# A change to a kernel

A Trainium2 kernel in Tile. Each change is traced through the code before it is run; then its result is given, and at the end why.

## The inputs

From the reference program:

~~~python
kernel_name = 'mk_adj_seq_d4_adj_256_b119c5'
~~~

The reference program's inputs, by name, type and shape:

~~~text
x: float32 [3327, 256]
adj: int32 [3327, 3327]
L0_gnn_Wt: float32 [64, 256]
L0_gnn_bt: float32 [64]
L0_gnn_Wa: float32 [1, 64]
L0_gnn_ba: float32 [1]
L0_gnn_Wp: float32 [256, 64]
L0_gnn_bp: float32 [256]
L0_gnn_gamma: float32 [256]
L0_gnn_beta: float32 [256]
L1_gnn_w_qkv: float32 [256, 768]
L1_gnn_w_proj: float32 [256, 256]
L1_gnn_b_proj: float32 [256]
L1_gnn_w1: float32 [256, 1024]
L1_gnn_b1: float32 [1024]
L1_gnn_w2: float32 [1024, 256]
L1_gnn_b2: float32 [256]
L1_gnn_g1: float32 [256]
L1_gnn_be1: float32 [256]
L1_gnn_g2: float32 [256]
L1_gnn_be2: float32 [256]
L2_gnn_w_qkv: float32 [256, 768]
L2_gnn_w_proj: float32 [256, 256]
L2_gnn_b_proj: float32 [256]
L2_gnn_w1: float32 [256, 1024]
L2_gnn_b1: float32 [1024]
L2_gnn_w2: float32 [1024, 256]
L2_gnn_b2: float32 [256]
L2_gnn_g1: float32 [256]
L2_gnn_be1: float32 [256]
L2_gnn_g2: float32 [256]
L2_gnn_be2: float32 [256]
L3_gnn_w_qkv: float32 [256, 768]
L3_gnn_w_proj: float32 [256, 256]
L3_gnn_b_proj: float32 [256]
L3_gnn_w1: float32 [256, 1024]
L3_gnn_b1: float32 [1024]
L3_gnn_w2: float32 [1024, 256]
L3_gnn_b2: float32 [256]
L3_gnn_g1: float32 [256]
L3_gnn_be1: float32 [256]
L3_gnn_g2: float32 [256]
L3_gnn_be2: float32 [256]
~~~

## The kernel

This version passes the check below. Parts that the changes do not touch are left out, as marked.

~~~python
from contextlib import ExitStack
import concourse.bass as bass
import concourse.tile as tile
from concourse import mybir
from concourse.masks import make_identity
from concourse._compat import with_exitstack
FP = mybir.dt.float32
BF = mybir.dt.bfloat16
I32 = mybir.dt.int32
AF = mybir.ActivationFunctionType
ALU = mybir.AluOpType
AX = mybir.AxisListType
PSUM = bass.MemoryType.PSUM
DRAM = bass.MemoryType.DRAM
P = 128
N = 3327
D = 256
HEADS = 8
HD = D // HEADS
FF = 1024
H0 = 64
LAYERS = (1, 2, 3)
EPS = 1e-5
NEG0 = -9000000000000000.0
DROP = -1e30
NONE_LEFT = -5e29
NB = (N + P - 1) // P
ROWS = [min(P, N - i * P) for i in range(NB)]
GROUPS = [list(range(g, min(g + 4, NB))) for g in range(0, NB, 4)]
# ... lines 30 to 37 stand in the diff
    ps_big = ctx.enter_context(tc.tile_pool(name="ps_big", bufs=2, space=PSUM))
    ps_tr = ctx.enter_context(tc.tile_pool(name="ps_tr", bufs=2, space=PSUM))
    ps_acc = ctx.enter_context(tc.tile_pool(name="ps_acc", bufs=2, space=PSUM))
    small = ctx.enter_context(tc.tile_pool(name="small", bufs=4))
    ident = const.tile([P, P], FP, name="ident")
    make_identity(nc, ident)
    ident_bf = const.tile([P, P], BF, name="ident_bf")
    nc.vector.tensor_copy(ident_bf, ident)
    ones = const.tile([P, P], FP, name="ones")
    nc.vector.memset(ones, 1.0)
    mhalf = const.tile([P, 4], FP, name="mhalf")
    nc.vector.memset(mhalf, -0.5)
    x_sb = const.tile([P, NB, D], FP, name="x_sb")
    nc.vector.memset(x_sb[96:P, NB - 1, :], 0.0)
    mask_dr = [dram.tile([ROWS[i], N], BF, name=f"mask{i}") for i in range(NB)]
    def rsigma(mv, n, name):
        r = small.tile([P, 4], FP, tag="rsig", name=f"rsig_{name}")
        nc.gpsimd.tensor_scalar(r[:, :n], mv[:, :n, 1], EPS, None, ALU.add)
        nc.gpsimd.tensor_tensor(r[:, :n], r[:, :n], mhalf[:, :n], ALU.pow)
        return r
    def moments(views, name):
        mv = small.tile([P, 4, 2], FP, tag="mv", name=f"mv_{name}")
        for j, v in enumerate(views):
            st = small.tile([P, 6], FP, tag="st", name=f"st_{name}_{j}")
            nc.vector.bn_stats(st, v)
            nc.vector.bn_aggr(mv[:, j, :], st)
        return mv, rsigma(mv, len(views), name)
    with tc.tile_pool(name="l0", bufs=1) as l0, tc.tile_pool(name="l0w", bufs=2) as l0w:
        wt_raw = l0.tile([H0, D], FP, name="wt_raw")
        nc.sync.dma_start(wt_raw, ins["L0_gnn_Wt"])
        wp_raw = l0.tile([P, 2, H0], FP, name="wp_raw")
        nc.sync.dma_start(wp_raw, ins["L0_gnn_Wp"].rearrange("(c p) h -> p c h", p=P))
        row = l0.tile([1, 3 * D + 2 * H0 + 1], FP, name="row")
        at = {}
        o = 0
        for name, n in (("gamma", D), ("beta", D), ("bp", D), ("bt", H0), ("Wa", H0), ("ba", 1)):
            src = ins[f"L0_gnn_{name}"]
            nc.sync.dma_start(row[:, o:o + n], src if len(src.shape) == 2 else src[None, :])
            at[name] = row[:, o:o + n]
            o += n
        for i in range(NB):
            nc.sync.dma_start(x_sb[:ROWS[i], i, :], ins["x"][i * P:i * P + ROWS[i], :])
        wtT = l0.tile([P, 2, H0], FP, name="wtT")
        wpT = l0.tile([H0, D], FP, name="wpT")
        pt = ps_tr.tile([P, TB, P], FP, tag="tr", name="pt_w")
        for c in range(2):
            nc.tensor.transpose(pt[:, c, :H0], wt_raw[:, c * P:(c + 1) * P], ident[:H0, :H0])
            nc.tensor.transpose(pt[:H0, 2 + c, :], wp_raw[:, c, :], ident)
        nc.vector.tensor_copy(wtT, pt[:, 0:2, :H0])
        nc.vector.tensor_copy(wpT.rearrange("h (c p) -> h c p", p=P), pt[:H0, 2:4, :])
        def over_partitions(name, n):
            t = l0.tile([P, n], FP, name=f"b_{name}")
            ps = ps_acc.tile([P, D], FP, tag="acc", name=f"pb_{name}")
            nc.tensor.matmul(ps[:, :n], ones[0:1, :], at[name], start=True, stop=True)
            nc.scalar.copy(t, ps[:, :n])
            return t
        gam_b = over_partitions("gamma", D)
        bet_b = over_partitions("beta", D)
        wa_b = over_partitions("Wa", H0)
        ba_b = over_partitions("ba", 1)
        h_sb = l0.tile([P, NB, H0 + 1], FP, name="h_sb")
        nc.vector.memset(h_sb, 1.0)
        for blocks in GROUPS:
            g = blocks[0]
            gr = sum(ROWS[i] for i in blocks)
            pb = ps_big.tile([P, 2, 512], FP, tag="big", name=f"px_{g}")
            for j, i in enumerate(blocks):
                for c in range(2):
                    nc.tensor.transpose(pb[:, c, j * P:j * P + ROWS[i]],
                                        x_sb[:ROWS[i], i, c * P:(c + 1) * P],
                                        ident[:ROWS[i], :ROWS[i]])
            xT = l0w.tile([P, 2, 512], FP, tag="xT", name=f"xT_{g}")
# ... lines 110 to 112 left out
                ps = ps_acc.tile([P, D], FP, tag="acc", name=f"ph_{i}")
# ... lines 114 to 116 left out
                nc.tensor.matmul(ps[:r, :H0], ones[0:1, :r], at["bt"], start=False, stop=True)
                nc.scalar.copy(h_sb[:r, i, :H0], ps[:r, :H0])
        ph = ps_acc.tile([P, D], FP, tag="acc", name="phsum")
# ... lines 120 to 123 left out
        hsum = l0.tile([P, H0], FP, name="hsum")
        nc.scalar.copy(hsum, ph[:, :H0])
        big = [P, NB, H0]
        t3 = l0.tile(big, FP, name="t3")
# ... lines 128 to 132 left out
        acc = l0.tile([P, NB, H0 + 1], FP, name="acc0")
# ... lines 134 to 136 left out
            a32 = l0w.tile([P, N], I32, tag="a32", name=f"a32_{i}")
            nc.sync.dma_start(a32[:r], ins["adj"][i * P:i * P + r, :])
            abf = l0w.tile([P, N], BF, tag="abf", name=f"abf_{i}")
# ... lines 140 to 143 left out
            pa = ps_acc.tile([P, D], FP, tag="acc", name=f"pa_{i}")
# ... lines 145 to 147 left out
                aT = l0w.tile([P, 8, P], FP, tag="aT", bufs=3, name=f"aT_{i}_{k0}")
# ... lines 149 to 160 left out
        def sv(name):
            return l0.tile([P, NB], FP, name=name)
        deg = acc[:, :, H0]
        non, ga, fa, m1, m0, tt = (sv(n) for n in ("non", "ga", "fa", "m1", "m0", "tt"))
# ... lines 165 to 173 left out
        mx = sv("mx")
# ... lines 175 to 186 left out
        nb = l0.tile(big, FP, name="nb")
# ... lines 188 to 195 left out
            nT = l0w.tile([H0, P], FP, tag="nT", name=f"nT_{i}")
            nc.scalar.copy(nT[:, :r], pt[:H0, 0, :r])
            ps = ps_acc.tile([P, D], FP, tag="acc", name=f"pp_{i}")
            nc.tensor.matmul(ps[:r], nT[:, :r], wpT, start=True, stop=False)
            nc.tensor.matmul(ps[:r], ones[0:1, :r], at["bp"], start=False, stop=True)
# ... lines 201 to 205 left out
    keep = ctx.enter_context(tc.tile_pool(name="keep", bufs=1))
    wts = ctx.enter_context(tc.tile_pool(name="wts", bufs=1))
    mkp = ctx.enter_context(tc.tile_pool(name="mkp", bufs=2))
    scp = ctx.enter_context(tc.tile_pool(name="scp", bufs=2))
    ptp = ctx.enter_context(tc.tile_pool(name="ptp", bufs=4))
    work = ctx.enter_context(tc.tile_pool(name="work", bufs=2))
# ... lines 212 to 216 left out
        def get(name):
            return ins[f"L{L}_gnn_{name}"]
        cols = work.tile([16, P], FP, tag="cols", name=f"cols_{L}")
# ... lines 220 to 228 left out
        pt = ps_tr.tile([P, TB, P], FP, tag="tr", name=f"ptc_{L}")
        nc.tensor.transpose(pt[:, 0, :16], cols, ident[:16, :16])
        pv = wts.tile([P, 16], FP, tag="pv", name=f"pv_{L}")
# ... lines 232 to 235 left out
    def norm_T(dst, src_ps, gain, shift, n):
        for c in range(2):
            nc.scalar.activation(dst[:, c, :n], src_ps[:, c, :n], AF.Identity,
                                 bias=shift[:, c:c + 1], scale=gain[:, c:c + 1])
# ... lines 240 to 242 left out
        gr = sum(ROWS[i] for i in blocks)
        mv, rs = moments([x_sb[:, i, :] for i in blocks], f"{L}_{g}")
        pb = ps_big.tile([P, 2, 512], FP, tag="big", name=f"pn_{L}_{g}")
        for j, i in enumerate(blocks):
            xn = work.tile([P, D], FP, tag="xn", name=f"xn_{L}_{i}")
# ... lines 248 to 252 left out
        hT = work.tile([P, 2, 512], FP, tag="hT", name=f"hT_{L}_{g}")
        norm_T(hT, pb, w["g1"], w["be1"], gr)
        for which, dst in ((0, qT), (1, kT)):
            pq = ps_big.tile([P, 2, 512], FP, tag="big", name=f"pq_{L}_{g}_{which}")
# ... lines 257 to 259 left out
                    nc.tensor.matmul(pq[:, m, :gr], w["w_qkv"][:, c, o:o + P], hT[:, c, :gr],
                                     start=(c == 0), stop=(c == 1))
# ... lines 262 to 267 left out
            pv = ps_acc.tile([P, D], FP, tag="acc", name=f"pv_{L}_{i}")
            for c in range(2):
                nc.tensor.matmul(pv[:r], hT[:, c, j * P:j * P + r], w["w_qkv"][:, c, 2 * D:],
                                 start=(c == 0), stop=(c == 1))
            nc.scalar.copy(v_sb[:r, i, :], pv[:r])
    class Block:
        def __init__(self, L, w, i):
            self.L, self.w, self.i, self.r = L, w, i, ROWS[i]
            self.id = f"{L}_{i}"
            self.S = {}
            self.mask = mkp.tile([P, N], BF, tag="mask", name=f"mask_{self.id}")
            nc.sync.dma_start(self.mask[:self.r], mask_dr[i])
            self.nmax = small.tile([P, HEADS], FP, tag="nmax", name=f"nmax_{self.id}")
            self.den = small.tile([P, HEADS], FP, tag="den", name=f"den_{self.id}")
# ... lines 282 to 284 left out
            S = self.S[h] = scp.tile([P, N], FP, tag="S", name=f"S_{self.id}_{h}")
            part = small.tile([P, len(SCH)], FP, tag="part", name=f"part_{self.id}_{h}")
            for n, (c0, cw) in enumerate(SCH):
                pb = ps_big.tile([P, 2, 512], FP, tag="big", name=f"ps_{self.id}_{h}_{n}")
# ... lines 289 to 305 left out
                self.acc = ps_acc.tile([P, D], FP, tag="acc", name=f"pav_{self.id}")
# ... lines 307 to 332 left out
        def project(self):
# ... lines 334 to 347 left out
            oT = work.tile([P, 2, P], FP, tag="oT", name=f"oT_{self.id}")
            nc.vector.tensor_copy(oT[:, :, :r], pt[:, 0:2, :r])
            ps = ps_acc.tile([P, D], FP, tag="acc", name=f"ppr_{self.id}")
            for c in range(2):
                nc.tensor.matmul(ps[:r], oT[:, c, :r], w["w_proj"][:, c, :],
                                 start=(c == 0), stop=False)
            nc.tensor.matmul(ps[:r], ones[0:1, :r], w["b_proj"], start=False, stop=True)
            xi = x_sb[:r, self.i, :]
            nc.vector.tensor_add(xi, xi, ps[:r])
        def norm(self):
            r = self.r
            xi = x_sb[:, self.i, :]
            mv, rs = moments([xi], f"f{self.id}")
            xn = work.tile([P, D], FP, tag="xn", name=f"xf_{self.id}")
            nc.vector.tensor_scalar(xn, xi, mv[:, 0, 0:1], rs[:, 0:1], ALU.subtract, ALU.mult)
            pt = ps_tr.tile([P, TB, P], FP, tag="tr", name=f"ptf_{self.id}")
            for c in range(2):
                nc.tensor.transpose(pt[:, c, :r], xn[:r, c * P:(c + 1) * P], ident[:r, :r])
            self.fT = work.tile([P, 2, P], FP, tag="fT", name=f"fT_{self.id}")
            norm_T(self.fT, pt, self.w["g2"], self.w["be2"], r)
        def up(self):
            r, w = self.r, self.w
            pb = ps_big.tile([P, 2, 512], FP, tag="big", name=f"pu_{self.id}")
            pb = pb.rearrange("p a (b c) -> p (a b) c", c=P)
            for f in range(FF // P):
                for c in range(2):
                    nc.tensor.matmul(pb[:, f, :r], w["w1"][:, c, f * P:(f + 1) * P],
                                     self.fT[:, c, :r], start=(c == 0), stop=(c == 1))
            self.gT = work.tile([P, FF // P, P], FP, tag="gT", name=f"gT_{self.id}")
            for f in range(FF // P):
                nc.scalar.activation(self.gT[:, f, :r], pb[:, f, :r], AF.Gelu_apprx_tanh,
                                     bias=w["b1"][:, f:f + 1])
        def down(self):
            r, w, i = self.r, self.w, self.i
            ps = ps_acc.tile([P, D], FP, tag="acc", name=f"pd_{self.id}")
            for f in range(FF // P):
                nc.tensor.matmul(ps[:r], self.gT[:, f, :r], w["w2"][:, f, :],
                                 start=(f == 0), stop=False)
            nc.tensor.matmul(ps[:r], ones[0:1, :r], w["b2"], start=False, stop=True)
            xi = x_sb[:r, i, :]
            nc.vector.tensor_add(xi, xi, ps[:r])
            if self.L == LAYERS[-1]:
                nc.sync.dma_start(out[i * P:i * P + r, :], xi)
    for L in LAYERS:
        w = load_weights(L)
        for blocks in GROUPS:
            qkv(L, w, blocks)
        late = []
        before = None
        for i in range(NB):
            b = Block(L, w, i)
            for h in range(HEADS):
                scores = b.scores(h)
                if before is not None:
                    pb, ph = before
                    next(scores)
                    next(scores)
                    for _ in pb.values(ph):
                        next(scores, None)
                    if late:
                        late.pop(0)()
                    if ph == HEADS - 1:
                        late = pb.rest()
                for _ in scores:
                    pass
                before = (b, h)
        b, h = before
        for _ in b.values(h):
# ... lines 416 to 421 stand in the diff
def kernel(**inputs):
    import numpy as _np
    import concourse.bacc as _bacc
    import concourse.tile as _tile
    from concourse import mybir as _mybir
    from concourse.bass_utils import run_bass_kernel_spmd as _run
    nc = _bacc.Bacc("TRN2", target_bir_lowering=False, num_devices=1)
    arrays, ins = {}, {}
    for name in _INS:
        a = _np.ascontiguousarray(inputs[name])
        arrays[f"in_{name}_dram"] = a
        ins[name] = nc.dram_tensor(f"in_{name}_dram", a.shape, _mybir.dt.from_np(a.dtype), kind="ExternalInput").ap()
    out = nc.dram_tensor("out_0_dram", (N, D), _mybir.dt.float32, kind="ExternalOutput").ap()
    with _tile.TileContext(nc) as tc:
        kernel_body(tc, ins, out)
    r = _run(nc, [arrays], core_ids=[0])
    return r.results[0]["out_0_dram"]
~~~

## The check

Each version is built for the chip and then run in the instruction-level simulator with its race detector on. The run must end, and the outputs must be finite and agree with the reference within bounds. A version can fail by a data race, a semaphore race, a deadlock, NaN or inf, wrong values, a read of memory that it has not written, or a refusal by the build. The simulator fills memory that was never written with NaN and refuses most reads of bytes that still belong to an earlier tile. Tile gives a tile its slot at its first write; tiles of one tag take their slots in the order in which the code first writes them, while other ready work may be reordered; a deadlock over slots is found when the kernel is built.

## Change 1, to the kernel above

~~~diff
--- before.py
+++ after.py
@@ -30,8 +30,20 @@
 SW = 1024
 SCH = [(c, min(SW, N - c)) for c in range(0, N, SW)]
 TB = 4
+U32 = mybir.dt.uint32
+CAPS = [40, 24, 22, 21, 20, 20, 19, 19, 18, 18, 17, 17, 17,
+        16, 16, 15, 15, 15, 14, 14, 13, 13, 12, 12, 11, 10]
+LMAX = CAPS[0]
+NSEG = 16
+SEG = NB * P // NSEG
+PADDED = NB * P
+KVW = {1: 528, 2: 512, 3: 512}
+T1W = 2 * D + LMAX
+GS = 4
+NBUF = 11
+CB = 2
 @with_exitstack
-def kernel_body(ctx: ExitStack, tc: tile.TileContext, ins, out: bass.AP):
+def general_path(ctx: ExitStack, tc: tile.TileContext, ins, out: bass.AP):
     nc = tc.nc
     const = ctx.enter_context(tc.tile_pool(name="const", bufs=1))
     dram = ctx.enter_context(tc.tile_pool(name="dram", bufs=1, space=DRAM))
@@ -416,6 +428,653 @@
             pass
         for f in b.rest():
             f()
+@with_exitstack
+def kernel_body(ctx: ExitStack, tc: tile.TileContext, ins, out: bass.AP):
+    nc = tc.nc
+    keep = ctx.enter_context(tc.tile_pool(name="s_keep", bufs=1))
+    dram = ctx.enter_context(tc.tile_pool(name="s_dram", bufs=1, space=DRAM))
+    flag = keep.tile([1, 1], I32, name="flag")
+    with ExitStack() as inner:
+        sparse_path(inner, tc, ins, out, dram, flag)
+    unfit = nc.values_load(flag[0:1, 0:1])
+    with tc.If(unfit > 0):
+        general_path(tc, ins, out)
+def sparse_path(ctx, tc, ins, out, dram, flag):
+    nc = tc.nc
+    const = ctx.enter_context(tc.tile_pool(name="s_const", bufs=1))
+    small = ctx.enter_context(tc.tile_pool(name="s_small", bufs=4))
+    ident = const.tile([P, P], FP, name="s_ident")
+    make_identity(nc, ident)
+    ident_bf = const.tile([P, P], BF, name="s_ident_bf")
+    nc.vector.tensor_copy(ident_bf, ident)
+    ones = const.tile([P, P], FP, name="s_ones")
+    nc.vector.memset(ones, 1.0)
+    ones_bf = const.tile([P, P], BF, name="s_ones_bf")
+    nc.vector.memset(ones_bf, 1.0)
+    perm = const.tile([P, NB], I32, name="perm")
+    rank = const.tile([P, NB], FP, name="rank")
+    t1 = dram.tile([PADDED, T1W], FP, name="t1")
+    kv = {1: dram.tile([PADDED + 1, KVW[1]], FP, name="kv1"),
+          2: dram.tile([PADDED, KVW[2]], FP, name="kv2"),
+          3: dram.tile([PADDED, KVW[3]], FP, name="kv3")}
+    def rsqrt(var, n, name):
+        ve, y, u, t = (small.tile([P, 4], FP, tag="rq" + k, name=f"rq{k}_{name}")[:, :n]
+                       for k in "vyut")
+        nc.vector.tensor_scalar(ve, var, EPS, None, ALU.add)
+        nc.vector.tensor_scalar(u.bitcast(I32), ve.bitcast(I32), 1, None, ALU.logical_shift_right)
+        nc.vector.tensor_scalar(y.bitcast(I32), u.bitcast(I32), -1.0, float(0x5f3759df),
+                                ALU.mult, ALU.add)
+        nc.vector.tensor_mul(u, y, y)
+        nc.vector.tensor_mul(u, u, ve)
+        nc.vector.scalar_tensor_tensor(t, u, -10.0 / 3.0, u, ALU.add, ALU.mult)
+        nc.vector.tensor_scalar(t, t, 0.375, 1.875, ALU.mult, ALU.add)
+        nc.vector.tensor_mul(y, y, t)
+        return y
+    def moments(views, name):
+        n = len(views)
+        mv = small.tile([P, 4, 2], FP, tag="mv", name=f"mv_{name}")
+        for j, v in enumerate(views):
+            st = small.tile([P, 6], FP, tag="st", name=f"st_{name}_{j}")
+            nc.vector.bn_stats(st, v)
+            nc.vector.bn_aggr(mv[:, j, :], st)
+        return mv, rsqrt(mv[:, :n, 1], n, name)
+    def norm_T(dst, views, gain, shift, pools, name):
+        ps, work = pools
+        n = len(views)
+        mv, rs = moments(views, name)
+        pb = ps(name)
+        for j, v in enumerate(views):
+            xn = work.tile([P, D], FP, tag="xn", name=f"xn_{name}_{j}")
+            nc.vector.tensor_scalar(xn, v, mv[:, j, 0:1], rs[:, j:j + 1],
+                                    ALU.subtract, ALU.mult)
+            for c in range(2):
+                nc.tensor.transpose(pb[:, c, j * P:(j + 1) * P], xn[:, c * P:(c + 1) * P], ident)
+        for c in range(2):
+            nc.scalar.activation(dst[:, c, :n * P], pb[:, c, :n * P], AF.Identity,
+                                 bias=shift[:, c:c + 1], scale=gain[:, c:c + 1])
+    def get(L, name):
+        return ins[f"L{L}_gnn_{name}"]
+    def gains(L, names, pool, ps, tag):
+        cols = pool.tile([16, P], FP, tag="cols" + tag, name=f"cols{tag}_{L}")
+        o, at = 0, {}
+        for name in names:
+            n = get(L, name).shape[0] // P
+            nc.sync.dma_start(cols[o:o + n, :], get(L, name).rearrange("(c p) -> c p", p=P))
+            at[name] = (o, n)
+            o += n
+        pt = ps(f"ptc{tag}_{L}")
+        nc.tensor.transpose(pt[:, 0, :o], cols[:o, :], ident[:o, :o])
+        pv = pool.tile([P, 16], FP, tag="pv" + tag, name=f"pv{tag}_{L}")
+        nc.scalar.copy(pv[:, :o], pt[:, 0, :o])
+        return {k: pv[:, a:a + n] for k, (a, n) in at.items()}
+    def load_qkv(L, pool, ps):
+        w = pool.tile([P, 2, 3 * D], FP, tag="w_qkv", name=f"s_w_qkv_{L}")
+        nc.sync.dma_start(w, get(L, "w_qkv").rearrange("(c p) n -> p c n", p=P))
+        return {"w_qkv": w, **gains(L, ("g1", "be1"), pool, ps, "a")}
+    with tc.tile_pool(name="a", bufs=1) as a, tc.tile_pool(name="aw", bufs=2) as aw, \
+            tc.tile_pool(name="a_ps", bufs=3, space=PSUM) as a_ps, \
+            tc.tile_pool(name="a_acc", bufs=1, space=PSUM) as a_acc:
+        def big(name):
+            return a_ps.tile([P, 2, 512], FP, tag="big", name=name)
+        seg_i = a.tile([P, SEG], I32, name="seg_i")
+        nc.gpsimd.iota(seg_i, pattern=[[1, SEG]], base=1, channel_multiplier=0)
+        seg1 = a.tile([P, SEG], BF, name="seg1")
+        nc.vector.tensor_copy(seg1, seg_i)
+        rows_i = a.tile([P, NB], I32, name="rows_i")
+        nc.gpsimd.iota(rows_i, pattern=[[P, NB]], base=0, channel_multiplier=1)
+        off_i = a.tile([P, NSEG, 8], I32, name="off_i")
+        nc.gpsimd.iota(off_i, pattern=[[SEG, NSEG], [0, 8]], base=0, channel_multiplier=0)
+        off = a.tile([P, NSEG, 8], FP, name="off")
+        nc.vector.tensor_copy(off, off_i)
+        tri_i = a.tile([P, P], I32, name="tri_i")
+        nc.gpsimd.iota(tri_i, pattern=[[1, P]], base=0, channel_multiplier=-1)
+        tri = a.tile([P, P], BF, name="tri")
+        nc.vector.tensor_scalar(tri, tri_i, 0.0, None, ALU.is_gt)
+        num_i = a.tile([P, P], I32, name="num_i")
+        nc.gpsimd.iota(num_i, pattern=[[1, P]], base=0, channel_multiplier=0)
+        num = a.tile([P, P], FP, name="num")
+        nc.vector.tensor_copy(num, num_i)
+        part_i = a.tile([P, 1], I32, name="part_i")
+        nc.gpsimd.iota(part_i, pattern=[[1, 1]], base=0, channel_multiplier=1)
+        part = a.tile([P, 1], FP, name="part")
+        nc.vector.tensor_copy(part, part_i)
+        x_sb = a.tile([P, NB, D], FP, name="s_x")
+        nc.vector.memset(x_sb[96:P, NB - 1, :], 0.0)
+        for i in range(NB):
+            nc.gpsimd.indirect_dma_start(
+                out=x_sb[:ROWS[i], i, :], out_offset=None, in_=ins["x"],
+                in_offset=bass.IndirectOffsetOnAxis(ap=rows_i[:ROWS[i], i:i + 1].bitcast(U32), axis=0))
+        wt_raw = a.tile([H0, D], FP, name="s_wt_raw")
+        nc.sync.dma_start(wt_raw, ins["L0_gnn_Wt"])
+        wp_raw = a.tile([P, 2, H0], FP, name="s_wp_raw")
+        nc.sync.dma_start(wp_raw, ins["L0_gnn_Wp"].rearrange("(c p) h -> p c h", p=P))
+        nrow = 3 * D + 2 * H0 + 1
+        row = a.tile([1, nrow], FP, name="s_row")
+        o = 0
+        for name, n in (("gamma", D), ("beta", D), ("bp", D), ("bt", H0), ("Wa", H0), ("ba", 1)):
+            src = ins[f"L0_gnn_{name}"]
+            nc.sync.dma_start(row[:, o:o + n], src if len(src.shape) == 2 else src[None, :])
+            o += n
+        zero = a.tile([1, KVW[1]], FP, name="zero")
+        nc.vector.memset(zero, 0.0)
+        nc.vector.memset(zero[:, 2 * D:2 * D + 1], float(N))
+        nc.scalar.dma_start(kv[1][0:1, :], zero)
+        cnt = a.tile([P, NB], FP, name="cnt")
+        deg = a.tile([P, NB], FP, name="deg")
+        nc.vector.memset(deg, 0.0)
+        OH = a.tile([P, NB, LMAX + 1], BF, name="OH")
+        before = a.tile([P, LMAX + 1], FP, name="before")
+        nc.vector.memset(before, 0.0)
+        class Group:
+            pass
+        def adjacency(gr, j):
+            i = gr.blocks[j]
+            r = ROWS[i]
+            a32 = aw.tile([P, N], I32, tag="a32", bufs=3, name=f"s_a32_{i}")
+            for p0, p1 in (((0, P),) if r == P else ((0, r // 16 * 16), (r // 16 * 16, r))):
+                nc.sync.dma_start(a32[p0:p1], ins["adj"][i * P + p0:i * P + p1, :])
+            abf = aw.tile([P, PADDED], BF, tag="abf", name=f"s_abf_{i}")
+            nc.gpsimd.memset(abf[:, N:], 0.0)
+            if r < P:
+                nc.gpsimd.memset(abf[96:P, :], 0.0)
+            nc.scalar.sign(abf[:r, :N], a32[:r])
+            v = aw.tile([P, NSEG, SEG], BF, tag="v", name=f"s_v_{i}")
+            (nc.vector if i < 4 else nc.gpsimd).tensor_mul(
+                v, abf.rearrange("p (s c) -> p s c", c=SEG),
+                seg1[:, None, :].to_broadcast([P, NSEG, SEG]))
+            for k0 in range(0, NB, 16):
+                ks = list(range(k0, min(k0 + 16, NB)))
+                pt = a_ps.tile([P, 16, P], BF, tag="big", name=f"s_ptb_{i}_{k0}")
+                for m, k in enumerate(ks):
+                    nc.tensor.transpose(pt[:, m, :], abf[:, k * P:(k + 1) * P], ident_bf)
+                nc.scalar.copy(gr.aT[:, k0:k0 + len(ks), j * P:(j + 1) * P], pt[:, :len(ks), :])
+            cand = aw.tile([P, NSEG, 8], FP, tag="cand", name=f"cand_{i}")
+            for s in range(NSEG):
+                nc.vector.max(out=cand[:, s, :], in_=v[:, s, :])
+            tmp = aw.tile([P, NSEG, 8], FP, tag="ctmp", name=f"ctmp_{i}")
+            nc.vector.scalar_tensor_tensor(tmp, cand, 0.0, off, ALU.is_gt, ALU.mult)
+            nc.vector.tensor_add(cand, cand, tmp)
+            c2 = cand.rearrange("p a b -> p (a b)")
+            for k in range(0, LMAX, 8):
+                top = gr.lists[:, j, k:k + 8]
+                nc.vector.max(out=top, in_=c2)
+                if k + 8 < LMAX:
+                    nc.vector.match_replace(out=c2, in_to_replace=top, in_values=c2, imm_value=0.0)
+        def setup():
+            wtT = a.tile([P, 2, H0], FP, name="s_wtT")
+            S.wpT = a.tile([H0, D], FP, name="s_wpT")
+            pt = big("s_pt_w")
+            for c in range(2):
+                nc.tensor.transpose(pt[:, 0, c * P:c * P + H0], wt_raw[:, c * P:(c + 1) * P],
+                                    ident[:H0, :H0])
+                nc.tensor.transpose(pt[:H0, 1, c * P:(c + 1) * P], wp_raw[:, c, :], ident)
+            nc.vector.tensor_copy(
+                wtT, pt[:, 0, :2 * P].rearrange("p (c h) -> p c h", c=2)[:, :, :H0])
+            nc.vector.tensor_copy(S.wpT, pt[:H0, 1, :D])
+            brow = a.tile([P, nrow], FP, name="s_brow")
+            pb = big("s_pb_row")
+            pbf = pb.rearrange("p a b -> p (a b)")
+            for c0 in range(0, nrow, 512):
+                cw = min(512, nrow - c0)
+                nc.tensor.matmul(pbf[:, c0:c0 + cw], ones[0:1, :], row[:, c0:c0 + cw],
+                                 start=True, stop=True)
+            nc.scalar.copy(brow, pbf[:, :nrow])
+            S.gam_b, S.bet_b, S.bp_b = (brow[:, k * D:(k + 1) * D] for k in range(3))
+            bt_b = brow[:, 3 * D:3 * D + H0]
+            wa_b = brow[:, 3 * D + H0:3 * D + 2 * H0]
+            ba_b = brow[:, nrow - 1:nrow]
+            h_sb = aw.tile([P, NB, H0], FP, tag="abf", name="s_h")
+            nc.vector.memset(h_sb[96:P, NB - 1, :], 0.0)
+            for g, blocks in enumerate(GROUPS):
+                gr = len(blocks) * P
+                pb = big(f"s_px_{g}")
+                for j, i in enumerate(blocks):
+                    for c in range(2):
+                        nc.tensor.transpose(pb[:, c, j * P:(j + 1) * P],
+                                            x_sb[:, i, c * P:(c + 1) * P], ident)
+                xT = aw.tile([P, 2, 512], FP, tag="hT", name=f"s_xT_{g}")
+                nc.vector.tensor_copy(xT[:, :, :gr], pb[:, :, :gr])
+                ph = big(f"s_ph_{g}")
+                for j, i in enumerate(blocks):
+                    for c in range(2):
+                        nc.tensor.matmul(ph[:, 0, j * H0:(j + 1) * H0], xT[:, c, j * P:(j + 1) * P],
+                                         wtT[:, c, :], start=(c == 0), stop=(c == 1))
+                for j, i in enumerate(blocks):
+                    r = ROWS[i]
+                    nc.vector.tensor_add(h_sb[:r, i, :], ph[:r, 0, j * H0:(j + 1) * H0], bt_b[:r])
+            hs = S.hs = a.tile([P, NB, 3 * H0 + 1], BF, name="s_hs")
+            nc.vector.memset(hs[:, :, 3 * H0:], 1.0)
+            rest = aw.tile([P, NB, H0], FP, tag="v", name="s_h_rest")
+            nc.vector.tensor_copy(hs[:, :, :H0], h_sb)
+            nc.vector.tensor_sub(rest, h_sb, hs[:, :, :H0])
+            nc.vector.tensor_copy(hs[:, :, H0:2 * H0], rest)
+            nc.vector.tensor_sub(rest, rest, hs[:, :, H0:2 * H0])
+            nc.vector.tensor_copy(hs[:, :, 2 * H0:3 * H0], rest)
+            S.fold = a.tile([P, H0], FP, name="s_fold")
+            nc.vector.tensor_copy(S.fold, ident[:, :H0])
+            nc.vector.tensor_add(S.fold, S.fold, ident[:, H0:])
+            ph = big("s_phsum")
+            for i in range(NB):
+                r = ROWS[i]
+                nc.tensor.matmul(ph[:, 0, :H0], ones[:r, :], h_sb[:r, i, :],
+                                 start=(i == 0), stop=(i == NB - 1))
+            S.hsum = a.tile([P, H0], FP, name="s_hsum")
+            nc.scalar.copy(S.hsum, ph[:, 0, :H0])
+            nc.vector.tensor_mul(rest, h_sb, wa_b[:, None, :].to_broadcast([P, NB, H0]))
+            s = S.s = a.tile([P, NB], FP, name="s_s")
+            nc.vector.tensor_reduce(s, rest, AX.X, ALU.add)
+            nc.vector.tensor_scalar(s, s, ba_b, None, ALU.add)
+            nc.vector.scalar_tensor_tensor(s, s, 0.2, s, ALU.mult, ALU.max)
+        def sums(gr):
+            g, blocks, w = gr.g, gr.blocks, len(gr.blocks) * P
+            pa = a_acc.tile([P, 512], FP, tag="av", name=f"s_pa_{g}")
+            pc = a_acc.tile([P, 512], FP, tag="den", name=f"s_pc_{g}")
+            for k in range(NB):
+                r = ROWS[k]
+                nc.tensor.matmul(pa[:, :w], S.hs[:r, k, :P], gr.aT[:r, k, :w],
+                                 start=(k == 0), stop=(k == NB - 1))
+                nc.tensor.matmul(pc[:H0 + 1, :w], S.hs[:r, k, P:], gr.aT[:r, k, :w],
+                                 start=(k == 0), stop=(k == NB - 1))
+            sa = aw.tile([P, 512], FP, tag="sa", bufs=1, name=f"s_sa_{g}")
+            sc = aw.tile([H0 + 1, 512], FP, tag="sc", bufs=1, name=f"s_sc_{g}")
+            nc.scalar.copy(sa[:, :w], pa[:, :w])
+            nc.scalar.copy(sc[:, :w], pc[:H0 + 1, :w])
+            pb = big(f"s_pback_{g}").rearrange("p a (b d) -> p (a b) d", d=2 * P)
+            gr.acc = aw.tile([P, 4, H0 + 1], FP, tag="acc", name=f"s_acc_{g}")
+            for j, i in enumerate(blocks):
+                nc.tensor.matmul(pb[:, j, :H0 + 1], sc[:, j * P:(j + 1) * P],
+                                 ident[:H0 + 1, :H0 + 1], start=True, stop=False)
+                nc.tensor.matmul(pb[:, j, :H0], sa[:, j * P:(j + 1) * P], S.fold,
+                                 start=False, stop=True)
+            nc.scalar.copy(gr.acc[:, :len(blocks), :], pb[:, :len(blocks), :H0 + 1])
+        def order_in(gr):
+            g, b0, n = gr.g, gr.blocks[0], len(gr.blocks)
+            full = aw.tile([P, 4, LMAX], FP, tag="full", bufs=1, name=f"full_{g}")
+            nc.vector.tensor_scalar(full[:, :n], gr.lists[:, :n], 0.0, None, ALU.is_gt)
+            nc.vector.tensor_reduce(cnt[:, b0:b0 + n], full[:, :n], AX.X, ALU.add)
+            nd = LMAX + 1
+            nc.vector.tensor_tensor(OH[:, b0:b0 + n, :],
+                                    num[:, None, :nd].to_broadcast([P, n, nd]),
+                                    cnt[:, b0:b0 + n, None].to_broadcast([P, n, nd]), ALU.is_equal)
+            pr = big(f"pr_{g}")
+            for j in range(n):
+                nc.tensor.matmul(pr[:, 0, j * nd:(j + 1) * nd], tri, OH[:, b0 + j, :],
+                                 start=True, stop=True)
+                nc.tensor.matmul(pr[:, 1, j * nd:(j + 1) * nd], ones_bf, OH[:, b0 + j, :],
+                                 start=True, stop=True)
+            t = aw.tile([P, 4, nd], FP, tag="place", name=f"place_{g}")
+            for j in range(n):
+                nc.vector.tensor_add(t[:, j, :], before, pr[:, 0, j * nd:(j + 1) * nd])
+                nc.vector.tensor_add(before, before, pr[:, 1, j * nd:(j + 1) * nd])
+            nc.vector.tensor_mul(t[:, :n], t[:, :n], OH[:, b0:b0 + n, :])
+            nc.vector.tensor_reduce(rank[:, b0:b0 + n], t[:, :n], AX.X, ALU.add)
+        def finish(gr):
+            g, blocks, acc = gr.g, gr.blocks, gr.acc
+            n = len(blocks)
+            def sv(name):
+                t = aw.tile([P, 4], FP, tag="s_" + name, bufs=1, name=f"s_{name}_{g}")
+                return t[:, :n]
+            sg = S.s[:, blocks[0]:blocks[0] + n]
+            dg = acc[:, :n, H0]
+            nc.vector.tensor_copy(deg[:, blocks[0]:blocks[0] + n], dg)
+            non, ga, fa, m1, m0, tt, mx, z = (
+                sv(k) for k in ("non", "ga", "fa", "m1", "m0", "tt", "mx", "z"))
+            nc.vector.tensor_scalar(non, dg, -1.0, float(N), ALU.mult, ALU.add)
+            nc.vector.tensor_scalar(ga, dg, 0.0, None, ALU.is_gt)
+            nc.vector.tensor_scalar(fa, non, 0.0, None, ALU.is_gt)
+            nc.vector.tensor_scalar(tt, ga, -NEG0, NEG0, ALU.mult, ALU.add)
+            nc.vector.tensor_mul(m1, sg, ga)
+            nc.vector.tensor_add(m1, m1, tt)
+            nc.vector.tensor_scalar(tt, fa, -1.0, 1.0, ALU.mult, ALU.add)
+            nc.vector.tensor_mul(m0, sg, tt)
+            nc.vector.scalar_tensor_tensor(m0, fa, NEG0, m0, ALU.mult, ALU.add)
+            nc.vector.tensor_max(mx, m1, m0)
+            nc.vector.tensor_sub(m1, m1, mx)
+            nc.vector.tensor_sub(m0, m0, mx)
+            nc.scalar.activation(m1, m1, AF.Exp)
+            nc.scalar.activation(m0, m0, AF.Exp)
+            nc.vector.tensor_mul(z, dg, m1)
+            nc.vector.tensor_mul(tt, non, m0)
+            nc.vector.tensor_add(z, z, tt)
+            nc.vector.reciprocal(z, z)
+            nc.vector.tensor_mul(m1, m1, z)
+            nc.vector.tensor_mul(m0, m0, z)
+            shape = [P, n, H0]
+            nb = aw.tile([P, 4, H0], FP, tag="nb", name=f"s_nb_{g}")[:, :n]
+            t3 = aw.tile([P, 4, H0], FP, tag="t3", bufs=1, name=f"s_t3_{g}")[:, :n]
+            nc.vector.tensor_sub(t3, S.hsum[:, None, :].to_broadcast(shape), acc[:, :n, :H0])
+            nc.vector.tensor_mul(t3, t3, m0[:, :, None].to_broadcast(shape))
+            nc.vector.tensor_mul(nb, acc[:, :n, :H0], m1[:, :, None].to_broadcast(shape))
+            nc.vector.tensor_add(nb, nb, t3)
+            pt = big(f"s_ptn_{g}")
+            for j in range(n):
+                nc.tensor.transpose(pt[:H0, 0, j * P:(j + 1) * P], nb[:, j, :], ident)
+            nT = aw.tile([H0, 512], FP, tag="nT", bufs=1, name=f"s_nT_{g}")
+            nc.scalar.copy(nT[:, :n * P], pt[:H0, 0, :n * P])
+            ps = big(f"s_pp_{g}").rearrange("p a (b d) -> p (a b) d", d=D)
+            for j in range(n):
+                nc.tensor.matmul(ps[:, j, :], nT[:, j * P:(j + 1) * P], S.wpT,
+                                 start=True, stop=True)
+            xg = x_sb[:, blocks[0]:blocks[0] + n, :]
+            nc.vector.tensor_add(xg, xg, ps[:, :n, :])
+            nc.vector.tensor_add(xg, xg, S.bp_b[:, None, :].to_broadcast([P, n, D]))
+            mv, rs = moments([x_sb[:, i, :] for i in blocks], f"l0_{g}")
+            for j, i in enumerate(blocks):
+                xi = x_sb[:, i, :]
+                nc.vector.scalar_tensor_tensor(xi, xi, mv[:, j, 0:1], S.gam_b, ALU.subtract, ALU.mult)
+                nc.vector.scalar_tensor_tensor(xi, xi, rs[:, j:j + 1], S.bet_b, ALU.mult, ALU.add)
+        def qkv_1(gr):
+            g, blocks = gr.g, gr.blocks
+            n = len(blocks)
+            hT = aw.tile([P, 2, 512], FP, tag="hT", name=f"s_hT_{g}")
+            norm_T(hT, [x_sb[:, i, :] for i in blocks], S.w1["g1"], S.w1["be1"],
+                   (lambda nm: big("s_pn_" + nm), aw), f"q1_{g}")
+            for j, i in enumerate(blocks):
+                pq = big(f"s_pq_{i}")
+                for c in range(2):
+                    nc.tensor.matmul(pq[:, 0, :], hT[:, c, j * P:(j + 1) * P],
+                                     S.w1["w_qkv"][:, c, D:], start=(c == 0), stop=(c == 1))
+                for c in range(2):
+                    nc.tensor.matmul(pq[:, 1, :D], hT[:, c, j * P:(j + 1) * P],
+                                     S.w1["w_qkv"][:, c, :D], start=(c == 0), stop=(c == 1))
+                nc.scalar.mul(gr.ql[:, j, :D], pq[:, 1, :D], HD ** -0.5)
+                kvr = aw.tile([P, 2 * D], FP, tag="kvr", name=f"s_kvr_{i}")
+                nc.vector.tensor_copy(kvr, pq[:, 0, :])
+                nc.scalar.dma_start(kv[1][1 + i * P:1 + (i + 1) * P, :2 * D], kvr)
+            nc.vector.tensor_copy(gr.ql[:, :n, D:].bitcast(I32), gr.lists[:, :n, :])
+            b0 = blocks[0] * P
+            rows = t1[b0:b0 + n * P, :].rearrange("(b p) c -> p b c", p=P)
+            nc.scalar.dma_start(rows[:, :, :D], x_sb[:, blocks[0]:blocks[0] + n, :])
+            nc.scalar.dma_start(rows[:, :, D:], gr.ql[:, :n, :])
+        class S:
+            pass
+        def rest_of(gr):
+            finish(gr)
+            qkv_1(gr)
+        last = None
+        for g, blocks in enumerate(GROUPS):
+            gr = Group()
+            gr.g, gr.blocks = g, blocks
+            gr.aT = aw.tile([P, NB, 512], BF, tag="aT", bufs=1, name=f"s_aT_{g}")
+            gr.lists = aw.tile([P, 4, LMAX], FP, tag="lists", name=f"lists_{g}")
+            gr.ql = aw.tile([P, 4, D + LMAX], FP, tag="ql", name=f"ql_{g}")
+            for j in range(len(blocks)):
+                adjacency(gr, j)
+                if j == 1 and last is not None:
+                    rest_of(last)
+            if g == 0:
+                S.w1 = load_qkv(1, a, lambda nm: big("s_" + nm))
+                setup()
+            order_in(gr)
+            sums(gr)
+            last = gr
+        nd = LMAX + 1
+        more = [a.tile([P, nd + 32], FP, name=f"more{k}") for k in range(2)]
+        for m in more:
+            nc.vector.memset(m, 0.0)
+        nc.vector.tensor_copy(more[0][:, :nd - 1], before[:, 1:])
+        cur = 0
+        for sh in (1, 2, 4, 8, 16, 32):
+            nc.vector.tensor_add(more[1 - cur][:, :nd], more[cur][:, :nd],
+                                 more[cur][:, sh:sh + nd])
+            cur = 1 - cur
+        more = more[cur][:, :nd]
+        t = aw.tile([P, NB, nd], FP, tag="v", name="t_more")
+        nc.vector.tensor_mul(t, OH, more[:, None, :].to_broadcast([P, NB, nd]))
+        r2 = a.tile([P, NB], FP, name="r2")
+        nc.vector.tensor_reduce(r2, t, AX.X, ALU.add)
+        nc.vector.tensor_add(rank, rank, r2)
+        wide = a.tile([P, NB, KVW[1] - 2 * D], FP, name="wide")
+        nc.vector.tensor_copy(wide, rank[:, :, None].to_broadcast(list(wide.shape)))
+        nc.scalar.dma_start(kv[1][1:, 2 * D:].rearrange("(b p) c -> p b c", p=P), wide)
+        hib = aw.tile([P, NB, NB], BF, tag="abf", name="hib")
+        lim = a.tile([P, NB], FP, name="lim")
+        nc.vector.tensor_scalar(lim, num[:, :NB], 1.0, float(P), ALU.add, ALU.mult)
+        rank_b = rank[:, :, None].to_broadcast([P, NB, NB])
+        nc.vector.tensor_tensor(hib, rank_b, lim[:, None, :].to_broadcast([P, NB, NB]), ALU.is_ge)
+        hi = a.tile([P, NB], FP, name="hi")
+        nc.vector.tensor_reduce(hi, hib, AX.X, ALU.add)
+        lo = a.tile([P, NB], FP, name="lo")
+        nc.vector.scalar_tensor_tensor(lo, hi, -float(P), rank, ALU.mult, ALU.add)
+        oh_lo = aw.tile([P, NB, P], BF, tag="v", name="oh_lo")
+        nc.vector.tensor_tensor(oh_lo, num[:, None, :].to_broadcast([P, NB, P]),
+                                lo[:, :, None].to_broadcast([P, NB, P]), ALU.is_equal)
+        ids = aw.tile([P, NB, 2, NB], BF, tag="abf", name="ids")
+        nc.vector.tensor_tensor(hib, num[:, None, :NB].to_broadcast([P, NB, NB]),
+                                hi[:, :, None].to_broadcast([P, NB, NB]), ALU.is_equal)
+        nc.vector.tensor_mul(ids[:, :, 0, :], hib, num[:, :NB, None].to_broadcast([P, NB, NB]))
+        nc.vector.tensor_scalar(ids[:, :, 1, :], hib, part, None, ALU.mult)
+        pp = big("pp_perm")
+        for i in range(NB):
+            nc.tensor.matmul(pp[:, 0, :2 * NB], oh_lo[:, i, :],
+                             ids[:, i, :, :].rearrange("p a b -> p (a b)"),
+                             start=(i == 0), stop=(i == NB - 1))
+        pf = a.tile([P, 2 * NB], FP, name="pf")
+        nc.vector.tensor_copy(pf, pp[:, 0, :2 * NB])
+        nc.vector.scalar_tensor_tensor(pf[:, :NB], pf[:, :NB], float(P), pf[:, NB:],
+                                       ALU.mult, ALU.add)
+        nc.vector.tensor_copy(perm, pf[:, :NB])
+        rest_of(last)
+        bad = a.tile([P, NB], FP, name="bad")
+        nc.vector.tensor_tensor(bad, deg, cnt, ALU.not_equal)
+        worst = a.tile([P, 1 + nd], FP, name="worst")
+        nc.vector.memset(worst, 0.0)
+        nc.vector.tensor_reduce(worst[:, 0:1], bad, AX.X, ALU.add)
+        first = [min([b for b in range(NB) if CAPS[b] <= d], default=NB) for d in range(nd)]
+        top = a.tile([1, nd], FP, name="top")
+        d = 0
+        while d < nd:
+            e = d
+            while e < nd and first[e] == first[d]:
+                e += 1
+            nc.vector.memset(top[:, d:e], float(P * first[d]))
+            d = e
+        nc.vector.tensor_tensor(worst[0:1, 1:], more[0:1, :], top, ALU.is_gt)
+        nc.vector.tensor_scalar(worst[0:1, 1:2], before[0:1, 0:1], 1.0, None, ALU.is_gt)
+        pw = big("pw_flag")
+        nc.tensor.matmul(pw[:, 0, :1 + nd], ones, worst, start=True, stop=True)
+        total = a.tile([1, 1], FP, name="total")
+        nc.vector.tensor_reduce(total, pw[0:1, 0, :1 + nd], AX.X, ALU.add)
+        nc.vector.tensor_scalar(total, total, 0.0, None, ALU.is_gt)
+        nc.vector.tensor_copy(flag, total)
+    big1 = ctx.enter_context(tc.tile_pool(name="b1", bufs=1))
+    wts = ctx.enter_context(tc.tile_pool(name="b_wts", bufs=1))
+    ring = ctx.enter_context(tc.tile_pool(name="b_ring", bufs=NBUF))
+    work = ctx.enter_context(tc.tile_pool(name="b_work", bufs=2))
+    one = ctx.enter_context(tc.tile_pool(name="b_one", bufs=1))
+    ps_o = ctx.enter_context(tc.tile_pool(name="b_ps_o", bufs=2, space=PSUM))
+    ps_t = ctx.enter_context(tc.tile_pool(name="b_ps_t", bufs=2, space=PSUM))
+    ps_b = ctx.enter_context(tc.tile_pool(name="b_ps_b", bufs=2, space=PSUM))
+    t2 = big1.tile([P, NB, T1W], FP, name="t2")
+    pad = big1.tile([P, NB, LMAX], FP, name="pad")
+    def one_bank(name):
+        return ps_t.tile([P, 2, 256], FP, tag="t", name=name)
+    def two_banks(name):
+        return ps_b.tile([P, 4, 256], FP, tag="b", name=name)
+    def load_rest(L):
+        w = gains(L, ("g2", "be2", "b1"), wts, one_bank, "b")
+        for name, c, n in (("w_proj", 2, D), ("w1", 2, FF), ("w2", 8, D)):
+            w[name] = wts.tile([P, c, n], FP, tag=name, name=f"s_{name}_{L}")
+            nc.sync.dma_start(w[name], get(L, name).rearrange("(c p) n -> p c n", p=P))
+        w["row"] = wts.tile([1, 2 * D], FP, tag="row", name=f"s_row_{L}")
+        for k, name in enumerate(("b_proj", "b2")):
+            nc.sync.dma_start(w["row"][:, k * D:(k + 1) * D], get(L, name)[None, :])
+        return w
+    def gather_rows(b):
+        nc.gpsimd.indirect_dma_start(
+            out=t2[:, b, :], out_offset=None, in_=t1,
+            in_offset=bass.IndirectOffsetOnAxis(ap=perm[:, b:b + 1].bitcast(U32), axis=0))
+    class Layer:
+        def __init__(self, L, w, nxt):
+            self.L, self.w, self.nxt = L, w, nxt
+            self.groups = [(b, s) for b in range(NB) for s in range(0, CAPS[b], GS)]
+            self.issued = 0
+            self.tiles = {}
+            self.rows = 0
+            self.bg = []
+        def issue(self):
+            if self.issued == len(self.groups):
+                return
+            L, W = self.L, KVW[self.L]
+            b, s0 = self.groups[self.issued]
+            self.issued += 1
+            while L == 1 and self.rows < min(NB, b + 3):
+                gather_rows(self.rows)
+                self.rows += 1
+            n = min(GS, CAPS[b] - s0)
+            t = ring.tile([P, GS * KVW[1]], FP, tag="kv", name=f"kv_{L}_{b}_{s0}")
+            t = t[:, :GS * W].rearrange("p (s c) -> p s c", c=W)
+            for s in range(n):
+                k = 2 * D + s0 + s
+                nc.gpsimd.indirect_dma_start(
+                    out=t[:, s, :], out_offset=None, in_=kv[L],
+                    in_offset=bass.IndirectOffsetOnAxis(ap=t2[:, b, k:k + 1].bitcast(U32), axis=0))
+            self.tiles[b, s0] = t
+        def scores(self, b, s0):
+            L, S = self.L, CAPS[b]
+            n = min(GS, S - s0)
+            t = self.tiles[b, s0]
+            if s0 == 0:
+                self.sc = work.tile([P, LMAX, HEADS], FP, tag="sc", name=f"sc_{L}_{b}")
+                if L == 1:
+                    nc.vector.tensor_scalar(pad[:, b, :S],
+                                            t2[:, b, 2 * D:2 * D + S].bitcast(I32),
+                                            0.0, DROP, ALU.is_equal, ALU.mult)
+            k = t[:, :n, :D]
+            nc.vector.tensor_mul(k, k, t2[:, b, None, D:2 * D].to_broadcast([P, n, D]))
+            nc.vector.tensor_reduce(self.sc[:, s0:s0 + n, :],
+                                    k.rearrange("p s (h d) -> p s h d", d=HD), AX.X, ALU.add)
+            if L == 1:
+                nc.scalar.copy(t2[:, b, 2 * D + s0:2 * D + s0 + n].bitcast(I32), t[:, :n, 2 * D])
+        def softmax(self, b):
+            L, S = self.L, CAPS[b]
+            sc = self.sc[:, :S, :]
+            nc.vector.tensor_add(sc, sc, pad[:, b, :S, None].to_broadcast([P, S, HEADS]))
+            mx = small.tile([P, HEADS], FP, tag="mx", name=f"mx_{L}_{b}")
+            nc.vector.tensor_reduce(mx, sc.rearrange("p s h -> p h s"), AX.X, ALU.max)
+            nc.vector.tensor_sub(sc, sc, mx[:, None, :].to_broadcast([P, S, HEADS]))
+            nc.scalar.activation(sc, sc, AF.Exp)
+        def values(self, b, s0):
+            L, S = self.L, CAPS[b]
+            n = min(GS, S - s0)
+            t = self.tiles.pop((b, s0))
+            if s0 == 0:
+                self.po = ps_o.tile([P, 512], FP, tag="o", name=f"po_{L}_{b}")
+            v = t[:, :n, D:2 * D].rearrange("p s (h d) -> p s h d", d=HD)
+            nc.vector.tensor_mul(v, v, self.sc[:, s0:s0 + n, :, None].to_broadcast([P, n, HEADS, HD]))
+            for s in range(n):
+                nc.tensor.matmul(self.po[:, :D], ident, t[:, s, D:2 * D],
+                                 start=(s0 + s == 0), stop=(s0 + s == S - 1))
+            self.issue()
+        def mean(self, b):
+            L, S = self.L, CAPS[b]
+            den = small.tile([P, HEADS], FP, tag="den", name=f"den_{L}_{b}")
+            nc.vector.tensor_reduce(den, self.sc[:, :S, :].rearrange("p s h -> p h s"),
+                                    AX.X, ALU.add)
+            nc.vector.reciprocal(den, den)
+            o = work.tile([P, D], FP, tag="o", name=f"o_{L}_{b}")
+            nc.vector.tensor_mul(o.rearrange("p (h d) -> p h d", d=HD),
+                                 self.po[:, :D].rearrange("p (h d) -> p h d", d=HD),
+                                 den[:, :, None].to_broadcast([P, HEADS, HD]))
+            self.bg.append(lambda: self.turn(b, o))
+        def turn(self, b, o):
+            pt = one_bank(f"pto_{self.L}_{b}")
+            for c in range(2):
+                nc.tensor.transpose(pt[:, c, :P], o[:, c * P:(c + 1) * P], ident)
+            oT = work.tile([P, 2, P], FP, tag="oT", name=f"oT_{self.L}_{b}")
+            nc.scalar.copy(oT, pt[:, :, :P])
+            self.bg.insert(0, lambda: self.project(b, oT))
+        def project(self, b, oT):
+            w = self.w
+            ps = one_bank(f"ppr_{self.L}_{b}")
+            nc.tensor.matmul(ps[:, 0, :], ones[0:1, :], w["row"][:, :D], start=True, stop=False)
+            for c in range(2):
+                nc.tensor.matmul(ps[:, 0, :], oT[:, c, :], w["w_proj"][:, c, :],
+                                 start=False, stop=(c == 1))
+            x = t2[:, b, :D]
+            nc.vector.tensor_add(x, x, ps[:, 0, :])
+            if b % CB == CB - 1:
+                self.bg[0:0] = self.chunk(b - CB + 1)
+        def chunk(self, b0):
+            L, w, nxt = self.L, self.w, self.nxt
+            blocks = list(range(b0, b0 + CB))
+            n = CB * P
+            views = [t2[:, b, :D] for b in blocks]
+            c = {}
+            def norm():
+                c["hT"] = work.tile([P, 2, n], FP, tag="hT", name=f"s_fT_{L}_{b0}")
+                norm_T(c["hT"], views, w["g2"], w["be2"], (one_bank, work), f"f{L}_{b0}")
+            def up(f0):
+                if f0 == 0:
+                    c["gT"] = one.tile([P, FF // P, n], FP, tag="gT", name=f"s_gT_{L}_{b0}")
+                pb = two_banks(f"pu_{L}_{b0}_{f0}")
+                for k in range(4):
+                    f = f0 + k
+                    for e in range(2):
+                        nc.tensor.matmul(pb[:, k, :], w["w1"][:, e, f * P:(f + 1) * P],
+                                         c["hT"][:, e, :], start=(e == 0), stop=(e == 1))
+                for k in range(4):
+                    f = f0 + k
+                    nc.scalar.activation(c["gT"][:, f, :], pb[:, k, :], AF.Gelu_apprx_tanh,
+                                         bias=w["b1"][:, f:f + 1])
+            def down(j):
+                ps = one_bank(f"pd_{L}_{b0}_{j}")
+                nc.tensor.matmul(ps[:, 0, :], ones[0:1, :], w["row"][:, D:], start=True, stop=False)
+                for f in range(FF // P):
+                    nc.tensor.matmul(ps[:, 0, :], c["gT"][:, f, j * P:(j + 1) * P], w["w2"][:, f, :],
+                                     start=False, stop=(f == FF // P - 1))
+                nc.vector.tensor_add(views[j], views[j], ps[:, 0, :])
+            def norm_next():
+                c["nT"] = work.tile([P, 2, n], FP, tag="hT", name=f"s_nT_{L}_{b0}")
+                norm_T(c["nT"], views, nxt["g1"], nxt["be1"], (one_bank, work), f"n{L}_{b0}")
+            def qkv(j):
+                b = blocks[j]
+                pq = two_banks(f"pq_{L}_{b}").rearrange("p a b -> p (a b)")
+                for c0, c1, o in ((0, 2 * D, D), (2 * D, 3 * D, 0)):
+                    for e in range(2):
+                        nc.tensor.matmul(pq[:, c0:c1], c["nT"][:, e, j * P:(j + 1) * P],
+                                         nxt["w_qkv"][:, e, o:o + c1 - c0],
+                                         start=(e == 0), stop=(e == 1))
+                kvr = work.tile([P, 2 * D], FP, tag="kvr", name=f"kvr_{L}_{b}")
+                nc.scalar.copy(kvr, pq[:, :2 * D])
+                nc.scalar.mul(t2[:, b, D:2 * D], pq[:, 2 * D:3 * D], HD ** -0.5)
+                nc.scalar.dma_start(kv[L + 1][b * P:(b + 1) * P, :], kvr)
+            def store(j):
+                b = blocks[j]
+                r = ROWS[b]
+                nc.gpsimd.indirect_dma_start(
+                    out=out, in_=t2[:r, b, :D], in_offset=None,
+                    out_offset=bass.IndirectOffsetOnAxis(ap=perm[:r, b:b + 1].bitcast(U32), axis=0))
+            nop = [lambda: None] * 2
+            steps = [norm, lambda: up(0), lambda: up(4), lambda: down(0), lambda: down(1)]
+            if nxt is not None:
+                steps += [norm_next, lambda: qkv(0), lambda: qkv(1)]
+            else:
+                steps += nop + [lambda: store(0)] + nop + [lambda: store(1)]
+            return steps
+        def run(self):
+            for _ in range(NBUF):
+                self.issue()
+            for b in range(NB):
+                starts = list(range(0, CAPS[b], GS))
+                steps = [lambda s=s: self.scores(b, s) for s in starts]
+                steps.append(lambda: self.softmax(b))
+                steps.append(None)
+                steps += [lambda s=s: self.values(b, s) for s in starts]
+                steps.append(lambda: self.mean(b))
+                for k, f in enumerate(steps):
+                    if f is not None:
+                        f()
+                    if self.bg:
+                        self.bg.pop(0)()
+            while self.bg:
+                self.bg.pop(0)()
+    w = load_rest(1)
+    for L in LAYERS:
+        nxt = load_qkv(L + 1, wts, one_bank) if L < LAYERS[-1] else None
+        Layer(L, w, nxt).run()
+        if nxt is not None:
+            w = load_rest(L + 1)
 _L0 = ["Wt", "bt", "Wa", "ba", "Wp", "bp", "gamma", "beta"]
 _LN = ["w_qkv", "w_proj", "b_proj", "w1", "b1", "w2", "b2", "g1", "be1", "g2", "be2"]
 _INS = ["x", "adj"] + [f"L0_gnn_{n}" for n in _L0] + [f"L{i}_gnn_{n}" for i in (1, 2, 3) for n in _LN]
~~~

### Trace

1. Hunks in order.
- Constants: `CAPS` (26 entries), `LMAX`=40, `SEG`=208, `PADDED`=3328, `T1W`=552, `NBUF`=11, `GS`=4. The old body is renamed `general_path`.
- New `kernel_body`: `flag`, `sparse_path`, `values_load`, then `tc.If(unfit > 0)` around the old body.
- `sparse_path`, first half (pools `a*`): adjacency lists, layer 0, ranks, `perm`, `flag`, and DRAM `t1`, `kv1`.
- Second half (pools `b*`): gather attention for three layers into `t2`, `kv2`, `kv3`, then a scatter to `out`.

2. PSUM. First half: `a_ps` has 3 buffers of [P,2,512] fp32, 4096 B each, so 6 banks; [P,16,P] BF is also 4096 B. `a_acc` has two one-bank tags. Total 8. Second half: `ps_o` 2, `ps_t` 2 (2x256x4 = 2048 B), `ps_b` 2x2 = 4. Total 8. `general_path` opens its pools after `inner` closes. All fit.

3. SBUF, second half, in bytes:
- `t2` 26x552x4 = 57408; `pad` 4160.
- `wts`: w1 8192, w2 8192, w_proj 2048, row 2048, w_qkv 6144, cols/pv 1152, total 27776.
- `ring` 11x8448 = 92928.
- `work` 2x(1280+1024+1024+2048+1024+2048) = 16896; gT 8192.
- Const 1792, small about 1024, flag 32.

The sum is 210208. The Trainium skill's SBUF page gives about 208 KiB usable, which is 212992. It fits with about 2.7 KiB left. The first half sums to about 203000 (a32 39924, aT 26624, x 26624, abf and v 13312 each, and the rest), which also fits.

4. Adjacency, block 0, block 4 and block 25. `abf[:, N:]` is zeroed, `sign` fills `[:r, :N]`, and for r=127 `abf[96:P, :]` is zeroed first, so row 127 and column 3327 hold zero. `seg1` holds 1..208, exact in bf16. `nc.vector.max` takes eight per segment, and `off` adds 208*s, so a list entry is column+1. More than eight in a segment makes `cnt` differ from `deg`, and `bad` raises the flag. Five rounds of eight fill 40 entries. Every byte of `v`, `cand` and `lists[:, j]` is written before it is read.

5. Does `aT` (bufs=1) or a shared tag lock up? Group g+1's first `aT` write needs `sums(g)`, which precedes it in the code. `rest_of(last)` runs after j=1 and uses only the previous group's `lists`, `ql` and `acc`, each with two slots. `s_h` and `s_h_rest` take one slot of `abf` and `v`, and their readers all precede block 4's tiles. `hib` and `ids` need both `abf` slots, after the last adjacency. No cycle appears.

6. `sums`: hs columns 0..127 go to `pa`, columns 128..192 (third part plus ones) to `pc[:65]`. The return matmuls write 65 columns with start=True and then add 64 with start=False. Two j share a bank; j=1's start clears only bits of a group that is already complete, which the Trainium skill's PSUM page permits. Column 64 (the degree) lacks a stop, but that page says `last_mm` has no observable effect on hardware. Values are right.

7. Ranks. `tri[p,m] = m>p` counts earlier rows with the same count; `before` carries totals. `more` starts as before[d+1], and shifts 1..32 give the suffix sum over 64 places, with zeros kept beyond 41. Six swaps end at buffer 0. Rank = earlier equals plus larger counts, so the padding row 3327 (count 0, last) has rank 3327. `perm[lo,hi]` sums one-hots of i<=25 and p<=127, exact in bf16, then i*128+p. It is a permutation.

8. Flag: `more[d] > P*first[d]` means some row has more neighbours than its block's cap. Entry d=0 is replaced by `before[0] > 1`, a real row without neighbours. Either case runs the general path, which rewrites `out`. No wrong output passes through here.

9. `kv1` bytes: row 0 comes from `zero` with N at column 512; rows 1..3328 columns :512 come from `kvr`, columns 512..527 from `wide`. `t1` columns 0..255 are x and 256..551 are `ql` (q, list); all 3328 rows are written. No gather reads an unwritten byte.

10. Index rewriting. At s0==0 `pad` is computed over all S entries before `nc.scalar.copy(t2[...].bitcast(I32), t[:, :n, 2 * D])` replaces entries s0..s0+n by ranks. Could it overwrite an index still needed? The gather that reads those entries has filled `t`, which the copy reads; later gathers read other columns. Null entries become 3327, a row inside `kv2`. Its scores get DROP from the kept `pad`. Closed.

11. Ring. Eleven groups are issued; block 0 needs ten before its first `values`. Until every group is issued, each `values` pops one and issues one, so eleven stay outstanding; block 1 needs six and block 25 three. At a layer's end all are consumed; layer 2 starts after the `bg` drain has written all of `kv2`. No slot deadlock.

12. Background steps. An odd block adds turn, project and eight steps (thirteen in all at the last layer); the two smallest blocks give 9+9 pops, and the remainder drains. `qkv(j)` overwrites `t2[:, b, D:2*D]` after `mean(b)`, past the last score of b. `w_qkv` (bufs=1) is reloaded after its layer's run. `pq` splits at column 512, on the bank edge. `store` for block 25 scatters 127 unique rows, leaving out id 3327.

13. `rsqrt`: the shift acts on raw bits, while the subtraction runs in fp32 and loses a few low bits of a guess. With a 3.4 % guess, r is off by 0.07, and `1.875 - 1.25r + 0.375r²` leaves about 0.31*0.07³ = 1e-4. Small for this check, though it is the loosest value in the change.

14. Operand legality: no GpSimd instruction touches PSUM; no VectorE instruction has two PSUM inputs; narrow PSUM writes are only bf16 transposes, of even runs; partition starts are 0 or 96. `max` takes bf16 in and fp32 out, and some tile names (`den_1_0`, `oT_1_0`) recur in `general_path`; the Trainium skill does not say anything against either.

15. Weighing: no fault was found. Remaining doubts are builder acceptance (recurring names, the body inside `tc.If`), 2.7 KiB of SBUF slack and 1e-4 in rsqrt. The riskiest new access is the index overwrite in `t2`, closed by `pad` at s0==0 and by the copy's reading of the gathered `t`. The forecast is a pass.

Verdict before the run: it passes the check (chance of passing: 71 in 100).

### Result

The version passed the check.

## Why change 1 passed

A near version produced NaN or inf:

~~~text
NonfiniteError: kv1_81 has 1920 nan elements, 2.840909090909091% of the runs that the gather moves
~~~

From that version to this one:

~~~diff
--- before.py
+++ after.py
@@ -825,6 +825,7 @@
         nc.vector.tensor_reduce(r2, t, AX.X, ALU.add)
         nc.vector.tensor_add(rank, rank, r2)
-        nc.scalar.dma_start(
-            kv[1][1:, 2 * D:2 * D + 1].rearrange("(b p) c -> p b c", p=P), rank[:, :, None])
+        wide = a.tile([P, NB, KVW[1] - 2 * D], FP, name="wide")
+        nc.vector.tensor_copy(wide, rank[:, :, None].to_broadcast(list(wide.shape)))
+        nc.scalar.dma_start(kv[1][1:, 2 * D:].rearrange("(b p) c -> p b c", p=P), wide)
         hib = aw.tile([P, NB, NB], BF, tag="abf", name="hib")
         lim = a.tile([P, NB], FP, name="lim")
~~~

The change could most easily have broken on the row width of `kv1`. Each layer-1 gather writes `t[:, s, :]`, a whole row of `KVW[1]` = 528 floats, yet the code uses only columns 0..511 and column 512 (`t[:, :n, 2 * D]`). Every column moved must have a writer.

Row 0 comes whole from `zero`. In rows 1..3328, `kvr` covers columns 0..511, and `wide`, 16 columns per block, covers 512..527.

The near version wrote only `2 * D:2 * D + 1` there, leaving columns 513..527 unwritten. Its message fits exactly: 128 rows times 15 columns is 1920, and 1920 of 128 x 528 = 67584 is 2.8409 %. That is one gather in which no partition takes row 0, likely the first entry of a block.

The deciding rule comes from the task's check and the message: never-written memory holds NaN, and the elements a gather moves are tested, used or not. No printed instruction computes on columns 513..527, so the stale floats would reach no output on a chip; that is not run.

The trace in hindsight. Step 9 decided it: it divided a `kv1` row into 0..511 from `kvr` and 512..527 from `wide` and found no unwritten byte gathered, the very gap of the near version. Step 15 ranked the index overwrite in `t2` above it; the passing run performs that access, and no run shown breaks it.

One clause is false as worded: the partition starts of 0 or 96 in step 14 hold for compute operands, while the second `a32` DMA of block 25 starts at partition 112 (`r // 16 * 16`); nothing rests on it. Recounts agree: 210208 bytes in the second half, ten, six and three groups in blocks 0, 1 and 25, thirteen background steps, 1e-4 in `rsqrt`.

The pass settles the doubts about recurring names, the body in `tc.If`, SBUF slack and the tolerance. No step rested on left-out lines; acceptance of the names and of `max` with bf16 input was left open.

To carry over. When a change gathers whole rows from a padded DRAM table, check that every column of the row width has a writer, including padding that no later instruction uses.
